# A change to a kernel

A Trainium2 kernel in raw Bass. Each change is traced through the code before it is run; then its result is given, and at the end why.

## The inputs

From the reference program:

~~~python
kernel_name = 'mk_gnn_resnorm_d2_gnn_r32_e14e48'
~~~

The reference program's inputs, by name, type and shape:

~~~text
x: float32 [3125, 64]
src: int32 [100000]
dst: int32 [100000]
edge_attr_3: float32 [100000, 3]
edge_weight1: float32 [100000, 1]
L0_gnn_Wi: float32 [128, 64]
L0_gnn_bi: float32 [128]
L0_gnn_Wq: float32 [4, 128, 128]
L0_gnn_bq: float32 [4, 128]
L0_gnn_Wk: float32 [4, 128, 128]
L0_gnn_bk: float32 [4, 128]
L0_gnn_Wv: float32 [4, 128, 128]
L0_gnn_bv: float32 [4, 128]
L0_gnn_Ws: float32 [4, 128, 128]
L0_gnn_bs: float32 [4, 128]
L0_gnn_Wbeta: float32 [4, 1, 384]
L0_gnn_ln_g: float32 [4, 128]
L0_gnn_ln_b: float32 [4, 128]
L0_gnn_W1: float32 [4, 512, 128]
L0_gnn_b1: float32 [4, 512]
L0_gnn_W2: float32 [4, 128, 512]
L0_gnn_b2: float32 [4, 128]
L0_gnn_Wo: float32 [64, 128]
L0_gnn_bo: float32 [64]
L1_gnn_mw1: float32 [144, 128]
L1_gnn_mb1: float32 [128]
L1_gnn_mw2: float32 [128, 64]
L1_gnn_mb2: float32 [64]
L1_gnn_uw1: float32 [128, 64]
L1_gnn_ub1: float32 [64]
L1_gnn_uw2: float32 [64, 64]
L1_gnn_ub2: float32 [64]
L1_gnn_ln_g: float32 [64]
L1_gnn_ln_b: float32 [64]
~~~

## The kernel

This version passes the check below. Parts that the changes do not touch are left out, as marked.

~~~python
from contextlib import ExitStack
import numpy as np
import concourse.bass as bass
from concourse import mybir
F32 = mybir.dt.float32
BF16 = mybir.dt.bfloat16
I32 = mybir.dt.int32
ALU = mybir.AluOpType
ACT = mybir.ActivationFunctionType
X = mybir.AxisListType.X
P = 128
N = 3125
E = 100000
L = 4
HEADS, DH = 8, 16
HID = HEADS * DH
NB = -(-N // P)
NPAD = NB * P
TILES = -(-E // P) + 2
SUPERS = (-(-E // P) + NB - 1 + NB) // 2 + 1
CH = 16
RING = 4
CHUNKS = RING * (-(-2 * SUPERS // (RING * CH)))
V = CHUNKS * CH
VC = -(-V // P)
TURNS = CHUNKS // RING
G = 4
NG = CH // G
VW = DH + 1
KVW = HID + HEADS * VW
BW = 5
NI = NB // BW
BIG = 1.0e30
START = (RING - 1) * NG + 1
NBASIS = 16
QS, BAND = 2 * HID, KVW
VEC0 = {"w0": 0, "w1": 128, "w2": 256, "g": 384, "b": 512, "b2": 640, "qs": 768, "kv": 1024}
# ... lines 38 to 41 left out
def build_program(nc, a, out):
    with ExitStack() as ctx:
        def sb(name, shape, dt=F32):
            return ctx.enter_context(nc.sbuf_tensor(name, shape, dt))
        def sem(name):
            return ctx.enter_context(nc.semaphore(name))
        def sems(name, n):
            return [sem(f"{name}{k}") for k in range(n)]
        bank = [ctx.enter_context(nc.psum_tensor(f"bank{k}", [P, 512], F32)) for k in range(8)]
        kv_table = nc.dram_tensor("kv_table", [NPAD, KVW], F32, kind="Internal").ap()
        src_table = nc.dram_tensor("src_table", [NPAD, HID], F32, kind="Internal").ap()
        flat_dst = nc.dram_tensor("flat_dst", [VC * P * P + P], F32, kind="Internal").ap()
        flat_rst = nc.dram_tensor("flat_rst", [VC * P * P + P], BF16, kind="Internal").ap()
        flat_len = nc.dram_tensor("flat_len", [VC * P * P], F32, kind="Internal").ap()
        flat_blk = nc.dram_tensor("flat_blk", [VC * P], I32, kind="Internal").ap()
        ident = sb("ident", [P, P])
        iota = sb("iota", [P, P])
        place = sb("place", [P, 2, VC])
        centers = sb("centers", [NBASIS, 1])
        ones = sb("ones", [P, P])
        h = sb("h", [P, NB, HID])
        xn = sb("xn", [P, NB, 64])
        qs = sb("qs", [P, NB, QS])
        acc = sb("acc", [P, NB, HEADS * VW])
# ... lines 66 to 77 left out
        w_2 = sb("w_2", [P, 4, HID])
        vec0 = sb("vec0", [P, VEC0_W])
# ... lines 80 to 88 left out
        flat_slots = slots[:, :, :, :].rearrange("p a c k -> p (a c k)")
# ... lines 90 to 105 left out
        scale = sb("scale", [P, HEADS])
        rbf = resets[0:NBASIS, :, :, :].rearrange("p a c e -> p (a c e)")[:, 0:4 * CH * P].bitcast(F32)\
            .rearrange("p (a k) -> p a k", a=2)
        at = [0]
        def node_tile(width):
            s = at[0]
            at[0] += width
            assert at[0] <= RING * CH * KVW
            return flat_slots[:, s:s + width]
        tsrc = node_tile(BW * P).rearrange("p (b k) -> p b k", b=BW)
        hT = node_tile(BW * P)
        kvst = node_tile(BW * KVW).rearrange("p (b k) -> p b k", b=BW)
        g1 = node_tile(4 * BW * P).rearrange("p (f k) -> p f k", f=4)
        at[0] = BW * P * 2
        o_t = node_tile(BW * P).rearrange("p (b k) -> p b k", b=BW)
        at[0] = BW * P * 2 + BW * KVW + 4 * BW * P
        t1 = node_tile(BW * P).rearrange("p (b k) -> p b k", b=BW)
        t2 = node_tile(BW * P).rearrange("p (b k) -> p b k", b=BW)
        dx = node_tile(BW * P).rearrange("p (b k) -> p b k", b=BW)
        den = sb("den", [P, BW, HEADS])
        rden = sb("rden", [P, BW, HEADS])
        st = [sb(f"st{k}", [P, BW]) for k in range(7)]
        su_f = flat_slots[:, 0:TILES]
        su_i = flat_slots[:, TILES:2 * TILES].bitcast(I32)
# ... lines 130 to 154 left out
        t_in, t_ps, t_out = sem("t_in"), sem("t_ps"), sem("t_out")
        m_ps, m_ev, ffn_ps, ffn_act = sem("m_ps"), sem("m_ev"), sem("ffn_ps"), sem("ffn_act")
        h_new, a_ps, a_ev, tab_out, post = sem("h_new"), sem("a_ps"), sem("a_ev"), sem("tab_out"), sem("post")
        act_req, act_ans = sem("act_req"), sem("act_ans")
        node_done, acc_zero = sem("node_done"), sem("acc_zero")
        idx_in = sems("idx_in", RING)
        kv_in = [sems(f"kv_in{k}_", NG) for k in range(RING)]
        slot_free = [sems(f"slot_free{k}_", NG) for k in range(RING)]
# ... lines 163 to 170 left out
        ex_done, ex_turned, w_done = sem("ex_done"), sem("ex_turned"), sem("w_done")
        acc_scaled, acc_done = sem("acc_scaled"), sem("acc_done")
        len_in, sq_done, rbf_done = sems("len_in", 2), sem("sq_done"), sem("rbf_done")
        silu_done, one_set = sem("silu_done"), sem("one_set")
        tab_free, out_free = sem("tab_free"), sem("out_free")
        out_ready, out_sent = sem("out_ready"), sem("out_sent")
        counted = [a_ev, a_ps, acc_done, acc_scaled, acc_zero, act_ans, act_req,
                   alpha_done, alpha_turned, arg_done, b_done, bwd_one, bwd_two, carries_packed,
                   carry_set, cols_copied, cols_turned, ex_done, ex_turned, f_done, ffn_act,
                   ffn_ps, fwd_one, fwd_two, gap_done, h_new, m_ev, m_ps,
                   max_done, node_done, oh_copied, oh_made, oh_turned, one_set, out_free,
                   out_ready, post, q_spread, rbf_done, rcol_done, rows_copied, rows_turned,
                   scale_done, shift_done, shift_spread, silu_done, spread_used, sq_done, t_in,
                   t_out, t_ps, tab_free, w_done,
                   *[s for ring in slot_free for s in ring]]
        LN_A, LN_B = NI + 2 * NI * L, NI + 2 * NI * L + 2 * NI
        N_CONST = 14
        def bc(ap, n):
            return ap.unsqueeze(1).to_broadcast([ap.shape[0], n, ap.shape[1]])
        def bcl(ap, n):
            return ap.unsqueeze(len(ap.shape)).to_broadcast([*ap.shape, n])
        def loaded(c, engine):
# ... lines 193 to 198 left out
        def _(sp):
# ... lines 200 to 224 left out
            def stage_indices(k, l, i):
                c = RING * i + k
                sp.wait_ge(spread_used, START + NG * (l * CHUNKS + c - RING + 1))
                sp.dma_start(idx[:, k, :], src_e[:, bass.ds(c * CH, CH)]).then_inc(idx_in[k], 16)
            sp.wait_ge(su_done, VC * 2)
            with sp.Fori(0, L) as l:
                sp.wait_ge(h_new, START + NI * (l + 1))
                for dst, name in ((w_qs, "w_qs"), (w_kv, "w_kv"), (w_1, "w_1"), (b_1, "b_1")):
                    sp.dma_start(dst[:, :], a[name][bass.ds(l * P, P), :]).then_inc(ld_layer, 16)
                sp.dma_start(w_2[:, :, :].rearrange("p a b -> p (a b)"), a["w_2"][bass.ds(l * P, P), :]).then_inc(ld_layer, 16)
                sp.dma_start(vec0[:, :], a["vec0"][bass.ds(l, 1), :].to_broadcast([P, VEC0_W])).then_inc(ld_layer, 16)
                with sp.Fori(0, NI) as i:
                    sp.wait_ge(a_ev, START + 2 * BW * (l * NI + i + 1))
                    sp.dma_start(kv_table[bass.ds(i * BW * P, BW * P), :].rearrange("(b p) k -> p b k", p=P),
                                 kvst).then_inc(tab_out, 16)
                    sp.wait_ge(tab_out, 16 * (l * NI + i + 1))
                    sp.sem_inc(tab_free, 1)
                with sp.Fori(0, TURNS) as i:
                    for k in range(RING):
                        stage_indices(k, l, i)
            with sp.Fori(0, NI) as i:
                sp.wait_ge(a_ev, START + 2 * BW * (L * NI + i + 1))
                sp.dma_start(src_table[bass.ds(i * BW * P, BW * P), :].rearrange("(b p) k -> p b k", p=P),
                             kvst[:, :, 0:HID]).then_inc(tab_out, 16)
                sp.wait_ge(tab_out, 16 * (L * NI + i + 1))
                sp.sem_inc(tab_free, 1)
            with sp.Fori(0, TURNS) as i:
                for k in range(RING):
                    stage_indices(k, L, i)
            with sp.Fori(0, NI - 1) as i:
                sp.wait_ge(out_ready, START + i + 1)
                sp.dma_start(out[bass.ds(i * BW * P, BW * P), :].rearrange("(b p) k -> p b k", p=P),
                             dx[:, :, 0:64]).then_inc(out_sent, 16)
                sp.wait_ge(out_sent, 16 * (i + 1))
                sp.sem_inc(out_free, 1)
# ... lines 260 to 298 left out
        def _(act):
            def turned(n):
                act.wait_ge(t_ps, START + n + 1)
                act.copy(hT[:, 0:4 * P], bank[0][:, :]).then_inc(t_out, 1)
                act.copy(hT[:, 4 * P:BW * P], bank[1][:, 0:P]).then_inc(t_out, 1)
# ... lines 304 to 307 left out
            def attend_step(l, i, k, ahead):
                g = l * CHUNKS + RING * i + k
                act.wait_ge(rows_turned, START + g + 1)
                act.wait_ge(f_done, START + g)
                act.wait_ge(gap_done, START + g)
                act.copy(f_in[:, :, :, 1:CH + 1], bank[5][0:1, 0:2 * P].rearrange("p (a h t) -> p a h t", a=2, t=CH))\
                    .then_inc(rows_copied, 1)
                act.wait_ge(b_done, START + g)
                act.copy(b_in[:, :, :, 0:CH], bank[5][0:1, 2 * P:4 * P].rearrange("p (a h t) -> p a h t", a=2, t=CH))\
                    .then_inc(rows_copied, 1)
                if ahead:
                    copy_onehots(g + 1, 0)
                    copy_onehots(g + 1, 1)
                act.wait_ge(cols_turned, START + g + 1)
                act.wait_ge(bwd_two, START + g)
                act.copy(icol[:, :], bank[5][:, 0:2]).then_inc(cols_copied, 1)
                act.wait_ge(shift_spread, START + g + 1)
                act.wait_ge(acc_scaled, START + g)
                act.activation(scale[:, :], bank[5][:, 8:16], ACT.Exp, scale=0.25).then_inc(scale_done, 1)
                act.wait_ge(arg_done, START + g + 1)
                act.wait_ge(ex_turned, START + g)
                act.activation(ex[:, :], bwd[:, :], ACT.Exp, scale=0.25).then_inc(ex_done, 1)
                if ahead:
                    copy_onehots(g + 1, 2)
                    copy_onehots(g + 1, 3)
            def load_lengths(c, k):
                act.wait_ge(q_spread, START + NG * (L * CHUNKS + c - 1))
                act.dma_start(rbf[:, k % 2, :],
                              flat_len[bass.ds(c * CH * P, CH * P)].rearrange("(a b) -> a b", a=1)
                              .to_broadcast([NBASIS, CH * P])).then_inc(len_in[k % 2], 16)
# ... lines 338 to 350 left out
            def silu(g, k, j):
                act.wait_ge(spread_used, START + NG * g + j + 1)
                s = slots[:, k, j * G:(j + 1) * G, HID:2 * HID]
                act.activation(s, s, ACT.Silu).then_inc(silu_done, 1)
            act.wait_ge(ld_const, 16 * 13)
            with act.Fori(0, NI) as i:
                turned(i)
                act.wait_ge(post, START + i + 1)
                act.activation(h[:, bass.ds(i * BW, BW), :], t1, ACT.Gelu).then_inc(h_new, 1)
            with act.Fori(0, L) as l:
                act.wait_ge(h_new, START + NI * (l + 1))
                with act.Fori(0, NI) as i:
                    n = NI + 2 * NI * l + i
                    act.wait_ge(t_ps, START + n)
                    act.copy(tsrc, h[:, bass.ds(i * BW, BW), :]).then_inc(t_in, 1)
                    turned(n)
                for j in range(NG):
# ... lines 368 to 370 left out
                        attend_step(l, i, k, True)
                for k in range(RING):
                    attend_step(l, TURNS - 1, k, k < RING - 1)
                with act.Fori(0, NI) as i:
                    act.wait_ge(act_req, START + 2 * (l * NI + i) + 1)
                    act.activation(st[1][:, :], st[0][:, :], ACT.Sigmoid).then_inc(act_ans, 1)
                    act.wait_ge(act_req, START + 2 * (l * NI + i) + 2)
                    act.activation(st[4][:, :], st[3][:, :], ACT.Sqrt).then_inc(act_ans, 1)
                    turned(NI + 2 * NI * l + NI + i)
                    for f in range(4):
                        for s in range(2):
                            act.wait_ge(ffn_ps, START + 8 * (l * NI + i) + 2 * f + s + 1)
                            act.activation(g1[:, f, s * 320:(s + 1) * 320], bank[2 + (2 * f + s) % 4][:, 0:320], ACT.Gelu,
                                           bias=b_1[:, f:f + 1]).then_inc(ffn_act, 1)
            act.wait_ge(h_new, START + NI * (L + 1))
            with act.Fori(0, NI) as i:
                act.wait_ge(t_ps, START + LN_A + 2 * i)
                act.copy(tsrc, h[:, bass.ds(i * BW, BW), :]).then_inc(t_in, 1)
                turned(LN_A + 2 * i)
                act.wait_ge(act_req, START + 2 * L * NI + i + 1)
                act.activation(st[4][:, :], st[3][:, :], ACT.Sqrt).then_inc(act_ans, 1)
                turned(LN_A + 2 * i + 1)
            load_lengths(0, 0)
            with act.Fori(0, TURNS - 1) as i:
# ... lines 395 to 398 left out
            with act.Fori(0, NI) as i:
                turned(LN_B + 3 * i)
                turned(LN_B + 3 * i + 1)
                act.wait_ge(act_req, START + 2 * L * NI + NI + 3 * i + 1)
                act.wait_ge(t_ps, START + LN_B + 3 * i + 2)
                act.activation(tsrc[:, :, 0:64], t1[:, :, 0:64], ACT.Silu).then_inc(t_in, 1)
                turned(LN_B + 3 * i + 2)
                for k in range(2):
                    act.wait_ge(act_req, START + 2 * L * NI + NI + 3 * i + 2 + k)
                    act.activation(st[4][:, :], st[3][:, :], ACT.Sqrt).then_inc(act_ans, 1)
        @block.tensor
        def _(pe):
            def turn_blocks(n):
                pe.wait_ge(t_in, START + n + 1)
                pe.wait_ge(t_out, START + 2 * n)
                for b in range(BW):
                    mm = pe.transpose(bank[b // 4][:, (b % 4) * P:(b % 4 + 1) * P], tsrc[:, b, :], ident[:, :])
                mm.then_inc(t_ps, 1)
            def times(n, m, weights, width, K=P):
                pe.wait_ge(t_out, START + 2 * n + 2)
                pe.wait_ge(m_ev, START + m)
# ... lines 420 to 448 left out
            def block_numbers(c):
                return loaded(c, mybir.EngineType.PE)
# ... lines 451 to 455 left out
            def attend_step(l, i, k, ahead):
                c = RING * i + k
                g = l * CHUNKS + c
                n, kn = g + 1, (k + 1) % RING
                pe.wait_ge(fwd_one, START + g + 1)
                pe.wait_ge(bwd_one, START + g + 1)
                pe.wait_ge(scale_done, START + g)
                for m, col in enumerate((fwd[:, P - 1:P], rcol[:, 0:1], bwd[:, 0:1], rcol[:, 1:2])):
                    mm = pe.transpose(bank[5][0:1, m * P:(m + 1) * P], col, ident[:, :])
                mm.then_inc(rows_turned, 1)
                if ahead:
                    blocks = block_numbers(c + 1)
                    turn(n, kn, 0)
                    turn(n, kn, 1)
                pe.wait_ge(carries_packed, START + 2 * g + 2)
                pe.wait_ge(rows_copied, START + 2 * g + 2)
                pe.matmul(bank[5][:, 0:1], c_row[:, 0, :], ones[0:1, 0:1], start=True, stop=True)
                pe.matmul(bank[5][:, 1:2], c_row[:, 1, :], ones[0:1, 0:1], start=True, stop=True)\
                    .then_inc(cols_turned, 1)
                if ahead:
                    rows(n, kn, 0, blocks)
                pe.wait_ge(shift_done, START + g + 1)
                pe.wait_ge(cols_copied, START + g + 1)
                pe.matmul(bank[5][:, 8:16], oh[:, k % 2, 0, :], shift[:, :], start=True, stop=True)\
                    .then_inc(shift_spread, 1)
                if ahead:
                    turn(n, kn, 2)
                    rows(n, kn, 1, blocks)
                pe.wait_ge(ex_done, START + g + 1)
                pe.transpose(bank[4][:, P:2 * P], ex[:, :], ident[:, :]).then_inc(ex_turned, 1)
                if ahead:
                    turn(n, kn, 3)
                    rows(n, kn, 2, blocks)
                add_up(g, k, 0, HEADS * VW, w_done, g)
                add_up(g, k, 1, HEADS * VW, w_done, g)
                if ahead:
                    rows(n, kn, 3, blocks)
                add_up(g, k, 2, HEADS * VW, w_done, g)
                add_up(g, k, 3, HEADS * VW, w_done, g)
                if ahead:
                    turn_alpha(n)
# ... lines 497 to 503 left out
            def message_step(i, k, ahead):
                c = RING * i + k
                g = L * CHUNKS + c
                n, kn = g + 1, (k + 1) % RING
                if ahead:
                    blocks = block_numbers(c + 1)
                    turn(n, kn, 0)
                    turn(n, kn, 1)
                    pe.wait_ge(rbf_done, START + c + 2)
                for j in range(NG):
                    add_up(g, k, j, HID + 1, silu_done, c)
                    if ahead:
                        rows(n, kn, j, blocks, c)
                        if j + 2 < NG:
                            turn(n, kn, j + 2)
# ... lines 519 to 532 left out
            with pe.Fori(0, L) as l:
# ... lines 534 to 551 left out
                with pe.Fori(0, NI) as i:
                    n = NI + 2 * NI * l + NI + i
                    r = l * NI + i
                    turn_blocks(n)
                    pe.wait_ge(t_out, START + 2 * n + 2)
                    for f in range(4):
                        for s in range(2):
                            k = 2 * f + s
                            pe.wait_ge(ffn_act, START + 8 * r + max(k - 3, 0))
                            pe.matmul(bank[2 + k % 4][:, 0:320], w_1[:, f * HID:(f + 1) * HID], hT[:, s * 320:(s + 1) * 320],
                                      start=True, stop=True).then_inc(ffn_ps, 1)
                    pe.wait_ge(ffn_act, START + 8 * r + 8)
                    pe.wait_ge(m_ev, START + NI + r)
                    for b in range(BW):
                        for f in range(4):
                            mm = pe.matmul(bank[6 + b // 4][:, (b % 4) * P:(b % 4 + 1) * P], g1[:, f, b * P:(b + 1) * P],
                                           w_2[:, f, :], start=(f == 0), stop=(f == 3))
                    mm.then_inc(m_ps, 1)
            M0 = NI + NI * L
            with pe.Fori(0, NI) as i:
                turn_blocks(LN_A + 2 * i)
                times(LN_A + 2 * i, M0 + i, w_o[:, :], 64)
                turn_blocks(LN_A + 2 * i + 1)
                pe.wait_ge(t_out, START + 2 * (LN_A + 2 * i + 1) + 2)
                for b in range(BW):
                    pe.wait_ge(a_ev, START + 2 * BW * (L * NI + i) + max(2 * b - 2, 0))
                    pe.matmul(bank[4 + b % 2][:, 0:2 * HID], hT[0:64, b * P:(b + 1) * P], m_1[:, :], start=True, stop=True)\
                        .then_inc(a_ps, 1)
# ... lines 580 to 592 left out
        def _(dve):
            class Steps:
                def __init__(self, s, base=0):
                    self.s, self.base, self.n = s, base, 0
                def __call__(self, ins):
                    self.n += 1
                    ins.then_inc(self.s, 1)
                    dve.wait_ge(self.s, self.base + self.n)
            step = Steps(su_step, 0)
            dve.memset(ones[:, :], 1.0)
            dve.memset(row[:, :, :], 0.0)
            dve.memset(shift[:, :], 0.0)
            dve.memset(f_in[:, :, :, :], -BIG)
            dve.memset(b_in[:, :, :, :], -BIG)
# ... lines 607 to 674 left out
            with dve.Fori(0, NI) as i:
# ... lines 676 to 683 left out
                dve.wait_ge(node_done, START + i + 1)
                dve.tensor_copy(st[5][:, :], ones[:, 0:BW]).then_inc(post, 1)
            def norm(step, width, request):
                y, z = t1[:, :, 0:width], t2[:, :, 0:width]
                step(dve.tensor_reduce(st[2][:, :], y, axis=X, op=ALU.add))
                step(dve.tensor_scalar(st[2][:, :], st[2][:, :], 1.0 / width, None, ALU.mult))
                step(dve.tensor_tensor(y, y, bcl(st[2][:, :], width), ALU.subtract))
                step(dve.tensor_tensor(z, y, y, ALU.mult))
                step(dve.tensor_reduce(st[5][:, :], z, axis=X, op=ALU.add))
                dve.tensor_scalar(st[3][:, :], st[5][:, :], 1.0 / width, 1e-5, ALU.mult, ALU.add).then_inc(act_req, 1)
                dve.wait_ge(act_ans, START + request)
                step(dve.reciprocal(st[6][:, :], st[4][:, :]))
                step(dve.tensor_tensor(y, y, bcl(st[6][:, :], width), ALU.mult))
            def onehots(g, k, c, half):
                H = CH // 2
                dve.tensor_tensor(oh[:, k % 2, half * H:(half + 1) * H, :], bc(iota[:, :], H),
                                  bcl(rel_e[:, bass.ds(c * CH + half * H, H)], P), ALU.is_equal).then_inc(oh_made, 1)
            def add_part(g, turn, k, s, blocks, width):
                dve.wait_ge(slot_free[k][s // 2], START + turn + 1)
                dve.wait_ge(acc_done, START + (CH // 2) * g + s)
                a_s, o = acc[:, blocks[s], 0:width], s % 2 * HEADS * VW
                dve.tensor_tensor(a_s, a_s, bank[6 + s // 2 % 2][:, o:o + width], ALU.add).then_inc(acc_done, 1)
            def block_numbers(c):
                return loaded(c, mybir.EngineType.DVE)
# ... lines 708 to 800 left out
            def message_step(i, k, ahead):
                c = RING * i + k
                turn = L * TURNS + i
                g = L * CHUNKS + c
                n, kn, turn_n = g + 1, (k + 1) % RING, turn + (k + 1) // RING
                if ahead:
                    onehots(n, kn, c + 1, 0)
                    onehots(n, kn, c + 1, 1)
                blocks = block_numbers(c)
                for j in range(NG):
                    add_part(g, turn, k, 2 * j, blocks, HID + 1)
                    if ahead:
                        messages(n, turn_n, kn, j)
                    add_part(g, turn, k, 2 * j + 1, blocks, HID + 1)
            with dve.Fori(0, L) as l:
                with dve.Fori(0, NI) as i:
                    ga = l * NI + i
                    dve.wait_ge(ld_layer, 96 * (l + 1))
                    dve.wait_ge(tab_free, START + ga)
                    for b in range(BW):
                        dve.wait_ge(a_ps, START + 2 * BW * ga + 2 * b + 1)
                        dve.tensor_tensor(qs[:, i * BW + b, :], bank[2 + b % 2][:, 0:QS], vec0[:, VEC0["qs"]:VEC0["qs"] + QS],
                                          ALU.add).then_inc(a_ev, 1)
                        dve.wait_ge(a_ps, START + 2 * BW * ga + 2 * b + 2)
                        dve.tensor_tensor(kvst[:, b, :], bank[4 + b % 2][:, 0:BAND], vec0[:, VEC0["kv"]:VEC0["kv"] + BAND],
                                          ALU.add).then_inc(a_ev, 1)
                dve.wait_ge(a_ev, START + 2 * BW * NI * (l + 1))
                dve.memset(f_out[:, :, :], -BIG).then_inc(node_done, 1)
                dve.memset(acc[:, :, :], 0.0).then_inc(acc_zero, 1)
                dve.wait_ge(acc_zero, START + l + 1)
                onehots(l * CHUNKS, 0, 0, 0)
                dve.wait_ge(node_done, START + NI + l + 1)
# ... lines 833 to 838 left out
                        attend_step(l, i, k, True)
                for k in range(RING):
                    attend_step(l, TURNS - 1, k, k < RING - 1)
                with dve.Fori(0, NI) as i:
                    r = l * NI + i
                    dve.wait_ge(acc_done, START + (CH // 2) * CHUNKS * (l + 1))
                    K = 25
                    step = Steps(post, START + NI + K * r)
                    bs = bass.ds(i * BW, BW)
                    a5 = acc[:, bs, :].rearrange("p b (h k) -> p b h k", h=HEADS)
                    xr = qs[:, bs, HID:2 * HID]
                    v = lambda name: bc(vec0[:, VEC0[name]:VEC0[name] + P], BW)
                    step(dve.tensor_scalar(den[:, :, :], a5[:, :, :, DH], 1e-16, None, ALU.add))
                    step(dve.reciprocal(rden[:, :, :], den[:, :, :]))
                    for b in range(BW):
                        step(dve.tensor_tensor(o_t[:, b, :].rearrange("p (h k) -> p h k", h=HEADS),
                                               acc[:, i * BW + b, :].rearrange("p (h k) -> p h k", h=HEADS)[:, :, 0:DH],
                                               bcl(rden[:, b, :], DH), ALU.mult))
                    step(dve.tensor_tensor(dx[:, :, :], o_t, xr, ALU.subtract))
                    step(dve.tensor_tensor(t1, o_t, v("w0"), ALU.mult))
                    step(dve.tensor_tensor(t2[:, :, :], xr, v("w1"), ALU.mult))
                    step(dve.tensor_tensor(t1, t1, t2[:, :, :], ALU.add))
                    step(dve.tensor_tensor(t2[:, :, :], dx[:, :, :], v("w2"), ALU.mult))
                    step(dve.tensor_tensor(t1, t1, t2[:, :, :], ALU.add))
                    dve.tensor_reduce(st[0][:, :], t1, axis=X, op=ALU.add).then_inc(act_req, 1)
                    dve.wait_ge(act_ans, START + 2 * r + 1)
                    step(dve.tensor_tensor(t2[:, :, :], dx[:, :, :], bcl(st[1][:, :], P), ALU.mult))
                    step(dve.tensor_tensor(t1, o_t, t2[:, :, :], ALU.subtract))
                    step(dve.tensor_tensor(t1, t1, h[:, bs, :], ALU.add))
                    norm(step, HID, 2 * r + 2)
                    step(dve.tensor_tensor(t1, t1, v("g"), ALU.mult))
                    assert step.n == K - 1 - 0, step.n
                    dve.wait_ge(t_ps, START + NI + 2 * NI * l + NI + i)
                    dve.tensor_tensor(tsrc, t1, v("b"), ALU.add).then_inc(t_in, 1)
                    dve.wait_ge(t_in, START + NI + 2 * NI * l + NI + i + 1)
                    step(dve.tensor_tensor(t2[:, :, :], tsrc, v("b2"), ALU.add))
                    dve.wait_ge(m_ps, START + NI + r + 1)
                    dve.tensor_tensor(h[:, bass.ds(i * BW, 4), :], bank[6][:, :].rearrange("p (b k) -> p b k", b=4), t2[:, 0:4, :],
                                      ALU.add).then_inc(m_ev, 1)
                    dve.tensor_tensor(h[:, i * BW + 4, :], bank[7][:, 0:P], t2[:, 4, :], ALU.add).then_inc(h_new, 1)
                    dve.wait_ge(m_ev, START + NI + r + 1)
                    dve.wait_ge(h_new, START + NI * (l + 1) + i + 1)
            P0 = NI + 25 * NI * L
            v1 = lambda name, w=64: bc(vec1[:, VEC1[name]:VEC1[name] + w], BW)
            with dve.Fori(0, NI) as i:
                bs = bass.ds(i * BW, BW)
                K = 11
                step = Steps(post, START + P0 + K * i)
                y = t1[:, :, 0:64]
                dve.wait_ge(m_ps, START + NI + NI * L + i + 1)
                step(dve.tensor_tensor(t1[:, 0:4, 0:64], bank[2][:, :].rearrange("p (b k) -> p b k", b=4)[:, :, 0:64],
                                       bc(vec1[:, VEC1["bo"]:VEC1["bo"] + 64], 4), ALU.add))
                dve.tensor_tensor(t1[:, 4, 0:64], bank[3][:, 0:64], vec1[:, VEC1["bo"]:VEC1["bo"] + 64], ALU.add).then_inc(m_ev, 1)
                dve.wait_ge(m_ev, START + NI + NI * L + i + 1)
                step(dve.tensor_tensor(y, y, xn[:, bs, :], ALU.add))
                norm(step, 64, 2 * L * NI + i + 1)
                step(dve.tensor_scalar(xn[:, bs, :], y, 0.0, None, ALU.add))
                dve.wait_ge(t_ps, START + LN_A + 2 * i + 1)
                dve.tensor_copy(tsrc[:, :, 0:64], y).then_inc(t_in, 1)
                step(dve.tensor_copy(st[5][:, :], ones[:, 0:BW]))
                assert step.n == K, step.n
                dve.wait_ge(tab_free, START + L * NI + i)
                for b in range(BW):
                    dve.wait_ge(a_ps, START + 2 * BW * L * NI + BW * i + b + 1)
                    dve.tensor_tensor(qs[:, i * BW + b, 0:HID], bank[4 + b % 2][:, HID:2 * HID],
                                      vec1[:, VEC1["mb1"]:VEC1["mb1"] + HID], ALU.add).then_inc(a_ev, 1)
                    dve.tensor_copy(kvst[:, b, 0:HID], bank[4 + b % 2][:, 0:HID]).then_inc(a_ev, 1)
            dve.wait_ge(tab_out, 16 * NI * (L + 1))
            dve.wait_ge(a_ev, START + 2 * BW * NI * (L + 1))
            dve.memset(slots[:, :, :, 2 * HID:2 * HID + 1], 1.0).then_inc(one_set, 1)
            dve.memset(acc[:, :, :], 0.0).then_inc(acc_zero, 1)
            dve.wait_ge(one_set, START + 1)
            dve.wait_ge(acc_zero, START + L + 1)
            onehots(L * CHUNKS, 0, 0, 0)
            onehots(L * CHUNKS, 0, 0, 1)
# ... lines 914 to 917 left out
                    message_step(i, k, True)
            for k in range(RING):
                message_step(TURNS - 1, k, k < RING - 1)
            P1 = P0 + 11 * NI
            dve.wait_ge(acc_done, START + (CH // 2) * CHUNKS * (L + 1))
            with dve.Fori(0, NI) as i:
                bs = bass.ds(i * BW, BW)
                K = 26
                step = Steps(post, START + P1 + K * i)
                M1 = NI + NI * L + NI + 3 * i
                T1 = LN_B + 3 * i
                R1 = 2 * L * NI + NI + 3 * i
                Q1 = 2 * L * NI + NI + 2 * i
                cnt = acc[:, bs, HID]
                step(dve.tensor_scalar(st[0][:, :], cnt, 1.0, None, ALU.max))
                step(dve.reciprocal(st[1][:, :], st[0][:, :]))
                step(dve.tensor_tensor(st[2][:, :], cnt, st[1][:, :], ALU.mult))
                dve.wait_ge(t_ps, START + T1)
                dve.tensor_tensor(tsrc, acc[:, bs, 0:HID], bcl(st[1][:, :], HID), ALU.mult).then_inc(t_in, 1)
                step(dve.tensor_tensor(t2[:, :, 0:64], v1("mb2"), bcl(st[2][:, :], 64), ALU.mult))
                def evac(m, other4, other1, out4, out1):
# ... lines 939 to 960 left out
RBF_WIDTH = (10.0 / (NBASIS - 1)) * 0.5
RBF_SCALE = -1.0 / (2.0 * RBF_WIDTH ** 2)
def lay_out(inp):
# ... lines 964 to 973 left out
    T = lambda w: w.transpose(0, 2, 1)
# ... lines 975 to 987 left out
    a["iota"] = np.tile(np.arange(P, dtype=np.float32), (P, 1))
# ... lines 989 to 992 left out
def kernel(**inputs):
# ... lines 994 to 998 left out
    aps = {k: nc.dram_tensor(f"in_{k}", v.shape, mybir.dt.from_np(v.dtype), kind="ExternalInput").ap() for k, v in laid.items()}
    out = nc.dram_tensor("out_0", (N, 64), F32, kind="ExternalOutput").ap()
# ... lines 1001 to 1004 left out
~~~

## The check

Each version is built for the chip and then run in the instruction-level simulator with its race detector on. The run must end, and the outputs must be finite and agree with the reference within bounds. A version can fail by a data race, a semaphore race, a deadlock, NaN or inf, wrong values, a read of memory that it has not written, or a refusal by the build. The simulator fills memory that was never written with NaN and refuses most reads of bytes that still belong to an earlier tile.

## Change 1, to the kernel above

~~~diff
--- before.py
+++ after.py
@@ -56,6 +56,7 @@
         flat_blk = nc.dram_tensor("flat_blk", [VC * P], I32, kind="Internal").ap()
         ident = sb("ident", [P, P])
         iota = sb("iota", [P, P])
+        eps = sb("eps", [P, 1])
         place = sb("place", [P, 2, VC])
         centers = sb("centers", [NBASIS, 1])
         ones = sb("ones", [P, P])
@@ -112,18 +113,19 @@
             at[0] += width
             assert at[0] <= RING * CH * KVW
             return flat_slots[:, s:s + width]
-        tsrc = node_tile(BW * P).rearrange("p (b k) -> p b k", b=BW)
+        def rows_of(n, width=P):
+            return node_tile(n * width).rearrange("p (b k) -> p b k", b=n)
+        tsrc = rows_of(BW)
         hT = node_tile(BW * P)
-        kvst = node_tile(BW * KVW).rearrange("p (b k) -> p b k", b=BW)
+        junk = flat_slots[:, at[0]:at[0] + 2 * NB * P].rearrange("p (b k) -> p b k", k=P)
+        kvst = rows_of(NB, KVW)
+        t1, t2, dx = rows_of(BW), rows_of(BW), rows_of(BW)
         g1 = node_tile(4 * BW * P).rearrange("p (f k) -> p f k", f=4)
-        at[0] = BW * P * 2
-        o_t = node_tile(BW * P).rearrange("p (b k) -> p b k", b=BW)
-        at[0] = BW * P * 2 + BW * KVW + 4 * BW * P
-        t1 = node_tile(BW * P).rearrange("p (b k) -> p b k", b=BW)
-        t2 = node_tile(BW * P).rearrange("p (b k) -> p b k", b=BW)
-        dx = node_tile(BW * P).rearrange("p (b k) -> p b k", b=BW)
-        den = sb("den", [P, BW, HEADS])
-        rden = sb("rden", [P, BW, HEADS])
+        o_all = rows_of(NB)
+        w02, w12 = node_tile(P), node_tile(P)
+        den, rden = node_tile(NB * HEADS), node_tile(NB * HEADS)
+        logit = rows_of(2, NB)
+        beta = node_tile(NB)
         st = [sb(f"st{k}", [P, BW]) for k in range(7)]
         su_f = flat_slots[:, 0:TILES]
         su_i = flat_slots[:, TILES:2 * TILES].bitcast(I32)
@@ -156,6 +158,7 @@
         m_ps, m_ev, ffn_ps, ffn_act = sem("m_ps"), sem("m_ev"), sem("ffn_ps"), sem("ffn_act")
         h_new, a_ps, a_ev, tab_out, post = sem("h_new"), sem("a_ps"), sem("a_ev"), sem("tab_out"), sem("post")
         act_req, act_ans = sem("act_req"), sem("act_ans")
+        sums_ready, squared, squares_ready, h_kept = sem("sums_ready"), sem("squared"), sem("squares_ready"), sem("h_kept")
         node_done, acc_zero = sem("node_done"), sem("acc_zero")
         idx_in = sems("idx_in", RING)
         kv_in = [sems(f"kv_in{k}_", NG) for k in range(RING)]
@@ -172,16 +175,16 @@
         acc_scaled, acc_done = sem("acc_scaled"), sem("acc_done")
         len_in, sq_done, rbf_done = sems("len_in", 2), sem("sq_done"), sem("rbf_done")
         silu_done, one_set = sem("silu_done"), sem("one_set")
-        tab_free, out_free = sem("tab_free"), sem("out_free")
+        out_free = sem("out_free")
         out_ready, out_sent = sem("out_ready"), sem("out_sent")
-        counted = [a_ev, a_ps, acc_done, acc_scaled, acc_zero, act_ans, act_req,
+        counted = [sums_ready, squared, squares_ready, h_kept, a_ev, a_ps, acc_done, acc_scaled, acc_zero, act_ans, act_req,
                    alpha_done, alpha_turned, arg_done, b_done, bwd_one, bwd_two, carries_packed,
                    carry_set, cols_copied, cols_turned, ex_done, ex_turned, f_done, ffn_act,
                    ffn_ps, fwd_one, fwd_two, gap_done, h_new, m_ev, m_ps,
                    max_done, node_done, oh_copied, oh_made, oh_turned, one_set, out_free,
                    out_ready, post, q_spread, rbf_done, rcol_done, rows_copied, rows_turned,
                    scale_done, shift_done, shift_spread, silu_done, spread_used, sq_done, t_in,
-                   t_out, t_ps, tab_free, w_done,
+                   t_out, t_ps, w_done,
                    *[s for ring in slot_free for s in ring]]
         LN_A, LN_B = NI + 2 * NI * L, NI + 2 * NI * L + 2 * NI
         N_CONST = 14
@@ -236,18 +239,14 @@
                 with sp.Fori(0, NI) as i:
                     sp.wait_ge(a_ev, START + 2 * BW * (l * NI + i + 1))
                     sp.dma_start(kv_table[bass.ds(i * BW * P, BW * P), :].rearrange("(b p) k -> p b k", p=P),
-                                 kvst).then_inc(tab_out, 16)
-                    sp.wait_ge(tab_out, 16 * (l * NI + i + 1))
-                    sp.sem_inc(tab_free, 1)
+                                 kvst[:, bass.ds(i * BW, BW), :]).then_inc(tab_out, 16)
                 with sp.Fori(0, TURNS) as i:
                     for k in range(RING):
                         stage_indices(k, l, i)
             with sp.Fori(0, NI) as i:
                 sp.wait_ge(a_ev, START + 2 * BW * (L * NI + i + 1))
                 sp.dma_start(src_table[bass.ds(i * BW * P, BW * P), :].rearrange("(b p) k -> p b k", p=P),
-                             kvst[:, :, 0:HID]).then_inc(tab_out, 16)
-                sp.wait_ge(tab_out, 16 * (L * NI + i + 1))
-                sp.sem_inc(tab_free, 1)
+                             kvst[:, bass.ds(i * BW, BW), 0:HID]).then_inc(tab_out, 16)
             with sp.Fori(0, TURNS) as i:
                 for k in range(RING):
                     stage_indices(k, L, i)
@@ -352,6 +351,8 @@
                 act.wait_ge(spread_used, START + NG * g + j + 1)
                 s = slots[:, k, j * G:(j + 1) * G, HID:2 * HID]
                 act.activation(s, s, ACT.Silu).then_inc(silu_done, 1)
+            def deviation(out, width):
+                return act.activation(out[:, :], st[5][:, :], ACT.Sqrt, bias=eps[:, 0:1], scale=1.0 / width)
             act.wait_ge(ld_const, 16 * 13)
             with act.Fori(0, NI) as i:
                 turned(i)
@@ -371,11 +372,19 @@
                         attend_step(l, i, k, True)
                 for k in range(RING):
                     attend_step(l, TURNS - 1, k, k < RING - 1)
+                act.wait_ge(act_req, START + l + 1)
+                act.activation(beta[:, :], logit[:, 0, :], ACT.Sigmoid).then_inc(act_ans, 1)
                 with act.Fori(0, NI) as i:
-                    act.wait_ge(act_req, START + 2 * (l * NI + i) + 1)
-                    act.activation(st[1][:, :], st[0][:, :], ACT.Sigmoid).then_inc(act_ans, 1)
-                    act.wait_ge(act_req, START + 2 * (l * NI + i) + 2)
-                    act.activation(st[4][:, :], st[3][:, :], ACT.Sqrt).then_inc(act_ans, 1)
+                    r = l * NI + i
+                    act.wait_ge(sums_ready, START + r + 1)
+                    for b in range(BW):
+                        sq = act.activation(t2[:, b, :], t1[:, b, :], ACT.Square, bias=st[2][:, b:b + 1],
+                                            accum_out=st[5][:, b:b + 1])
+                    sq.then_inc(squared, 1)
+                    act.wait_ge(squared, START + r + 1)
+                    deviation(st[3], HID).then_inc(squares_ready, 1)
+                    act.wait_ge(t_in, START + NI + 2 * NI * l + NI + i + 1)
+                    act.copy(h[:, bass.ds(i * BW, BW), :], tsrc).then_inc(h_kept, 1)
                     turned(NI + 2 * NI * l + NI + i)
                     for f in range(4):
                         for s in range(2):
@@ -387,8 +396,8 @@
                 act.wait_ge(t_ps, START + LN_A + 2 * i)
                 act.copy(tsrc, h[:, bass.ds(i * BW, BW), :]).then_inc(t_in, 1)
                 turned(LN_A + 2 * i)
-                act.wait_ge(act_req, START + 2 * L * NI + i + 1)
-                act.activation(st[4][:, :], st[3][:, :], ACT.Sqrt).then_inc(act_ans, 1)
+                act.wait_ge(act_req, START + L + i + 1)
+                deviation(st[4], 64).then_inc(act_ans, 1)
                 turned(LN_A + 2 * i + 1)
             load_lengths(0, 0)
             with act.Fori(0, TURNS - 1) as i:
@@ -399,13 +408,13 @@
             with act.Fori(0, NI) as i:
                 turned(LN_B + 3 * i)
                 turned(LN_B + 3 * i + 1)
-                act.wait_ge(act_req, START + 2 * L * NI + NI + 3 * i + 1)
+                act.wait_ge(act_req, START + L + NI + 3 * i + 1)
                 act.wait_ge(t_ps, START + LN_B + 3 * i + 2)
                 act.activation(tsrc[:, :, 0:64], t1[:, :, 0:64], ACT.Silu).then_inc(t_in, 1)
                 turned(LN_B + 3 * i + 2)
                 for k in range(2):
-                    act.wait_ge(act_req, START + 2 * L * NI + NI + 3 * i + 2 + k)
-                    act.activation(st[4][:, :], st[3][:, :], ACT.Sqrt).then_inc(act_ans, 1)
+                    act.wait_ge(act_req, START + L + NI + 3 * i + 2 + k)
+                    deviation(st[4], 64).then_inc(act_ans, 1)
         @block.tensor
         def _(pe):
             def turn_blocks(n):
@@ -563,9 +572,10 @@
                     pe.wait_ge(ffn_act, START + 8 * r + 8)
                     pe.wait_ge(m_ev, START + NI + r)
                     for b in range(BW):
+                        o = bank[6 + b // 4][:, (b % 4) * P:(b % 4 + 1) * P]
                         for f in range(4):
-                            mm = pe.matmul(bank[6 + b // 4][:, (b % 4) * P:(b % 4 + 1) * P], g1[:, f, b * P:(b + 1) * P],
-                                           w_2[:, f, :], start=(f == 0), stop=(f == 3))
+                            pe.matmul(o, g1[:, f, b * P:(b + 1) * P], w_2[:, f, :], start=(f == 0), stop=False)
+                        mm = pe.matmul(o, ones[0:1, :], vec0[0:1, VEC0["b2"]:VEC0["b2"] + P], start=False, stop=True)
                     mm.then_inc(m_ps, 1)
             M0 = NI + NI * L
             with pe.Fori(0, NI) as i:
@@ -600,6 +610,7 @@
                     dve.wait_ge(self.s, self.base + self.n)
             step = Steps(su_step, 0)
             dve.memset(ones[:, :], 1.0)
+            dve.memset(eps[:, :], 1e-5)
             dve.memset(row[:, :, :], 0.0)
             dve.memset(shift[:, :], 0.0)
             dve.memset(f_in[:, :, :, :], -BIG)
@@ -689,8 +700,7 @@
                 step(dve.tensor_scalar(st[2][:, :], st[2][:, :], 1.0 / width, None, ALU.mult))
                 step(dve.tensor_tensor(y, y, bcl(st[2][:, :], width), ALU.subtract))
                 step(dve.tensor_tensor(z, y, y, ALU.mult))
-                step(dve.tensor_reduce(st[5][:, :], z, axis=X, op=ALU.add))
-                dve.tensor_scalar(st[3][:, :], st[5][:, :], 1.0 / width, 1e-5, ALU.mult, ALU.add).then_inc(act_req, 1)
+                dve.tensor_reduce(st[5][:, :], z, axis=X, op=ALU.add).then_inc(act_req, 1)
                 dve.wait_ge(act_ans, START + request)
                 step(dve.reciprocal(st[6][:, :], st[4][:, :]))
                 step(dve.tensor_tensor(y, y, bcl(st[6][:, :], width), ALU.mult))
@@ -812,17 +822,18 @@
                     if ahead:
                         messages(n, turn_n, kn, j)
                     add_part(g, turn, k, 2 * j + 1, blocks, HID + 1)
+            K_MIX, K_NORM, K_OUT = 4, 5, 10
+            KL = K_MIX + K_NORM * NI
             with dve.Fori(0, L) as l:
                 with dve.Fori(0, NI) as i:
                     ga = l * NI + i
                     dve.wait_ge(ld_layer, 96 * (l + 1))
-                    dve.wait_ge(tab_free, START + ga)
                     for b in range(BW):
                         dve.wait_ge(a_ps, START + 2 * BW * ga + 2 * b + 1)
                         dve.tensor_tensor(qs[:, i * BW + b, :], bank[2 + b % 2][:, 0:QS], vec0[:, VEC0["qs"]:VEC0["qs"] + QS],
                                           ALU.add).then_inc(a_ev, 1)
                         dve.wait_ge(a_ps, START + 2 * BW * ga + 2 * b + 2)
-                        dve.tensor_tensor(kvst[:, b, :], bank[4 + b % 2][:, 0:BAND], vec0[:, VEC0["kv"]:VEC0["kv"] + BAND],
+                        dve.tensor_tensor(kvst[:, i * BW + b, :], bank[4 + b % 2][:, 0:BAND], vec0[:, VEC0["kv"]:VEC0["kv"] + BAND],
                                           ALU.add).then_inc(a_ev, 1)
                 dve.wait_ge(a_ev, START + 2 * BW * NI * (l + 1))
                 dve.memset(f_out[:, :, :], -BIG).then_inc(node_done, 1)
@@ -839,50 +850,70 @@
                         attend_step(l, i, k, True)
                 for k in range(RING):
                     attend_step(l, TURNS - 1, k, k < RING - 1)
-                with dve.Fori(0, NI) as i:
-                    r = l * NI + i
-                    dve.wait_ge(acc_done, START + (CH // 2) * CHUNKS * (l + 1))
-                    K = 25
-                    step = Steps(post, START + NI + K * r)
+                dve.wait_ge(acc_done, START + (CH // 2) * CHUNKS * (l + 1))
+                step = Steps(post, START + NI + KL * l)
+                w = lambda name: vec0[:, VEC0[name]:VEC0[name] + P]
+                dve.tensor_tensor(w02, w("w0"), w("w2"), ALU.add)
+                dve.tensor_tensor(w12, w("w1"), w("w2"), ALU.subtract)
+                rows17 = acc[:, :, :].rearrange("p b (h k) -> p (b h) k", h=HEADS)
+                step(dve.tensor_scalar(den, rows17[:, :, DH], 1e-16, None, ALU.add))
+                step(dve.reciprocal(rden, den))
+                step(dve.tensor_tensor(o_all.rearrange("p b (h d) -> p (b h) d", h=HEADS), rows17[:, :, 0:DH], bcl(rden, DH),
+                                       ALU.mult))
+                for b in range(NB):
+                    dve.scalar_tensor_tensor(out=junk[:, b, :], in0=o_all[:, b, :], scalar=1.0, in1=w02,
+                                             op0=ALU.mult, op1=ALU.mult, accum_out=logit[:, 0, b:b + 1])
+                for b in range(NB):
+                    ins = dve.scalar_tensor_tensor(out=junk[:, NB + b, :], in0=qs[:, b, HID:2 * HID], scalar=1.0, in1=w12,
+                                                   op0=ALU.mult, op1=ALU.mult, accum_out=logit[:, 1, b:b + 1])
+                step(ins)
+                dve.tensor_tensor(logit[:, 0, :], logit[:, 0, :], logit[:, 1, :], ALU.add).then_inc(act_req, 1)
+                assert step.n == K_MIX, step.n
+                def mix_and_norm(i, r, update):
+                    step = Steps(post, START + NI + KL * l + K_MIX + K_NORM * i)
                     bs = bass.ds(i * BW, BW)
-                    a5 = acc[:, bs, :].rearrange("p b (h k) -> p b h k", h=HEADS)
-                    xr = qs[:, bs, HID:2 * HID]
-                    v = lambda name: bc(vec0[:, VEC0[name]:VEC0[name] + P], BW)
-                    step(dve.tensor_scalar(den[:, :, :], a5[:, :, :, DH], 1e-16, None, ALU.add))
-                    step(dve.reciprocal(rden[:, :, :], den[:, :, :]))
+                    dve.wait_ge(t_in, START + NI + 2 * NI * l + NI + i)
+                    step(dve.tensor_tensor(dx, qs[:, bs, HID:2 * HID], o_all[:, bs, :], ALU.subtract))
+                    dve.wait_ge(squares_ready, START + r)
+                    step(dve.tensor_tensor(t1, o_all[:, bs, :], h[:, bs, :], ALU.add))
+                    dve.wait_ge(act_ans, START + l + 1)
                     for b in range(BW):
-                        step(dve.tensor_tensor(o_t[:, b, :].rearrange("p (h k) -> p h k", h=HEADS),
-                                               acc[:, i * BW + b, :].rearrange("p (h k) -> p h k", h=HEADS)[:, :, 0:DH],
-                                               bcl(rden[:, b, :], DH), ALU.mult))
-                    step(dve.tensor_tensor(dx[:, :, :], o_t, xr, ALU.subtract))
-                    step(dve.tensor_tensor(t1, o_t, v("w0"), ALU.mult))
-                    step(dve.tensor_tensor(t2[:, :, :], xr, v("w1"), ALU.mult))
-                    step(dve.tensor_tensor(t1, t1, t2[:, :, :], ALU.add))
-                    step(dve.tensor_tensor(t2[:, :, :], dx[:, :, :], v("w2"), ALU.mult))
-                    step(dve.tensor_tensor(t1, t1, t2[:, :, :], ALU.add))
-                    dve.tensor_reduce(st[0][:, :], t1, axis=X, op=ALU.add).then_inc(act_req, 1)
-                    dve.wait_ge(act_ans, START + 2 * r + 1)
-                    step(dve.tensor_tensor(t2[:, :, :], dx[:, :, :], bcl(st[1][:, :], P), ALU.mult))
-                    step(dve.tensor_tensor(t1, o_t, t2[:, :, :], ALU.subtract))
-                    step(dve.tensor_tensor(t1, t1, h[:, bs, :], ALU.add))
-                    norm(step, HID, 2 * r + 2)
-                    step(dve.tensor_tensor(t1, t1, v("g"), ALU.mult))
-                    assert step.n == K - 1 - 0, step.n
+                        ins = dve.scalar_tensor_tensor(out=t1[:, b, :], in0=dx[:, b, :], scalar=beta[:, bass.ds(i * BW + b, 1)],
+                                                       in1=t1[:, b, :], op0=ALU.mult, op1=ALU.add,
+                                                       accum_out=st[4][:, b:b + 1])
+                    step(ins)
+                    dve.tensor_scalar(st[2][:, :], st[4][:, :], -1.0 / HID, None, ALU.mult).then_inc(sums_ready, 1)
+                    dve.wait_ge(sums_ready, START + r + 1)
+                    for b in range(BW):
+                        ins = dve.scalar_tensor_tensor(out=dx[:, b, :], in0=t1[:, b, :], scalar=st[2][:, b:b + 1], in1=w("g"),
+                                                       op0=ALU.add, op1=ALU.mult)
+                    step(ins)
+                    dve.wait_ge(squares_ready, START + r + 1)
+                    step(dve.reciprocal(st[6][:, :], st[3][:, :]))
                     dve.wait_ge(t_ps, START + NI + 2 * NI * l + NI + i)
-                    dve.tensor_tensor(tsrc, t1, v("b"), ALU.add).then_inc(t_in, 1)
-                    dve.wait_ge(t_in, START + NI + 2 * NI * l + NI + i + 1)
-                    step(dve.tensor_tensor(t2[:, :, :], tsrc, v("b2"), ALU.add))
+                    dve.wait_ge(h_kept, START + r)
+                    for b in range(BW):
+                        ins = dve.scalar_tensor_tensor(out=tsrc[:, b, :], in0=dx[:, b, :], scalar=st[6][:, b:b + 1], in1=w("b"),
+                                                       op0=ALU.mult, op1=ALU.add)
+                    ins.then_inc(t_in, 1)
+                    assert step.n == K_NORM, step.n
+                    if update:
+                        add_feed_forward(i - 1, r - 1)
+                def add_feed_forward(i, r):
                     dve.wait_ge(m_ps, START + NI + r + 1)
-                    dve.tensor_tensor(h[:, bass.ds(i * BW, 4), :], bank[6][:, :].rearrange("p (b k) -> p b k", b=4), t2[:, 0:4, :],
-                                      ALU.add).then_inc(m_ev, 1)
-                    dve.tensor_tensor(h[:, i * BW + 4, :], bank[7][:, 0:P], t2[:, 4, :], ALU.add).then_inc(h_new, 1)
-                    dve.wait_ge(m_ev, START + NI + r + 1)
-                    dve.wait_ge(h_new, START + NI * (l + 1) + i + 1)
-            P0 = NI + 25 * NI * L
+                    dve.wait_ge(h_kept, START + r + 1)
+                    h4, h1 = h[:, bass.ds(i * BW, 4), :], h[:, i * BW + 4, :]
+                    dve.tensor_tensor(h4, h4, bank[6][:, :].rearrange("p (b k) -> p b k", b=4), ALU.add).then_inc(m_ev, 1)
+                    dve.tensor_tensor(h1, h1, bank[7][:, 0:P], ALU.add).then_inc(h_new, 1)
+                mix_and_norm(0, l * NI, False)
+                with dve.Fori(1, NI) as i:
+                    mix_and_norm(i, l * NI + i, True)
+                add_feed_forward(NI - 1, l * NI + NI - 1)
+            P0 = NI + KL * L
             v1 = lambda name, w=64: bc(vec1[:, VEC1[name]:VEC1[name] + w], BW)
             with dve.Fori(0, NI) as i:
                 bs = bass.ds(i * BW, BW)
-                K = 11
+                K = K_OUT
                 step = Steps(post, START + P0 + K * i)
                 y = t1[:, :, 0:64]
                 dve.wait_ge(m_ps, START + NI + NI * L + i + 1)
@@ -891,18 +922,17 @@
                 dve.tensor_tensor(t1[:, 4, 0:64], bank[3][:, 0:64], vec1[:, VEC1["bo"]:VEC1["bo"] + 64], ALU.add).then_inc(m_ev, 1)
                 dve.wait_ge(m_ev, START + NI + NI * L + i + 1)
                 step(dve.tensor_tensor(y, y, xn[:, bs, :], ALU.add))
-                norm(step, 64, 2 * L * NI + i + 1)
+                norm(step, 64, L + i + 1)
                 step(dve.tensor_scalar(xn[:, bs, :], y, 0.0, None, ALU.add))
                 dve.wait_ge(t_ps, START + LN_A + 2 * i + 1)
                 dve.tensor_copy(tsrc[:, :, 0:64], y).then_inc(t_in, 1)
                 step(dve.tensor_copy(st[5][:, :], ones[:, 0:BW]))
                 assert step.n == K, step.n
-                dve.wait_ge(tab_free, START + L * NI + i)
                 for b in range(BW):
                     dve.wait_ge(a_ps, START + 2 * BW * L * NI + BW * i + b + 1)
                     dve.tensor_tensor(qs[:, i * BW + b, 0:HID], bank[4 + b % 2][:, HID:2 * HID],
                                       vec1[:, VEC1["mb1"]:VEC1["mb1"] + HID], ALU.add).then_inc(a_ev, 1)
-                    dve.tensor_copy(kvst[:, b, 0:HID], bank[4 + b % 2][:, 0:HID]).then_inc(a_ev, 1)
+                    dve.tensor_scalar(kvst[:, i * BW + b, 0:HID], bank[4 + b % 2][:, 0:HID], 0.0, None, ALU.add).then_inc(a_ev, 1)
             dve.wait_ge(tab_out, 16 * NI * (L + 1))
             dve.wait_ge(a_ev, START + 2 * BW * NI * (L + 1))
             dve.memset(slots[:, :, :, 2 * HID:2 * HID + 1], 1.0).then_inc(one_set, 1)
@@ -918,16 +948,15 @@
                     message_step(i, k, True)
             for k in range(RING):
                 message_step(TURNS - 1, k, k < RING - 1)
-            P1 = P0 + 11 * NI
+            P1 = P0 + K_OUT * NI
             dve.wait_ge(acc_done, START + (CH // 2) * CHUNKS * (L + 1))
             with dve.Fori(0, NI) as i:
                 bs = bass.ds(i * BW, BW)
-                K = 26
+                K = 24
+                Q1 = L + NI + 2 * i
                 step = Steps(post, START + P1 + K * i)
                 M1 = NI + NI * L + NI + 3 * i
                 T1 = LN_B + 3 * i
-                R1 = 2 * L * NI + NI + 3 * i
-                Q1 = 2 * L * NI + NI + 2 * i
                 cnt = acc[:, bs, HID]
                 step(dve.tensor_scalar(st[0][:, :], cnt, 1.0, None, ALU.max))
                 step(dve.reciprocal(st[1][:, :], st[0][:, :]))
~~~

### Trace

1. The diff, in order.
- `eps` [P,1] is added. The node tiles move inside `flat_slots`: `kvst` now holds all NB=25 blocks, `junk` overlays it, and `o_all`, `w02`, `w12`, `den`, `rden`, `logit`, `beta` are new slices.
- Semaphores `sums_ready`, `squared`, `squares_ready`, `h_kept` join `counted`; `tab_free` goes.
- SP drops its `tab_out` waits and the `tab_free` increments, and stores slices of `kvst`.
- ACT gains `deviation`, one Sigmoid per layer, Squares with `accum_out`, and a copy from `tsrc` back to `h`.
- PE adds a K=1 matmul of `ones` and `b2` into banks 6 and 7.
- DVE memsets `eps` and shortens `norm`. It mixes all blocks at once, then runs `mix_and_norm(i)` and, after it, `add_feed_forward(i - 1)`. The step constants change.

2. Do the slices fit? KVW = 128 + 8·17 = 264, so the limit is 4·16·264 = 16896 elements. `tsrc` and `hT` end at 1280, `kvst` (6600) at 7880, `t1`, `t2`, `dx` at 9800, `g1` at 12360, `o_all` at 15560, `w02`/`w12` at 15816, `den`/`rden` at 16216, `logit` at 16266, `beta` at 16291. `junk` takes 6400 of the 6600 elements of `kvst`. It fits, and the printed `assert` agrees.

3. Is `kvst` overwritten while its DMA still reads it? Within a layer each block `i * BW + b` is written once, so the `tab_free` wait is not needed for that. Against `junk` and the gathers into `slots`, the order can come from a wait on `tab_out` after the last store. The gather lines on GpSimd are left out, so whether they wait on it directly cannot be settled here. The diff names no change there, and `tab_free` no longer exists, so those lines do not use it. The final phase does print `dve.wait_ge(tab_out, 16 * NI * (L + 1))`, which is the full total, the only value that means all data landed.

4. Step counts. Mix: `den`, `rden`, `o_all`, `ins` make 4 = K_MIX. Norm: `dx`, `t1`, mix, centred `dx`, reciprocal make 5 = K_NORM. So KL = 4 + 25 = 29 and layer l starts at START+NI+29l. `norm` now has 6 steps, and the output loop has 2+6+2 = 10 = K_OUT. The last loop has two norms, each shorter by one: 26 becomes 24. All agree.

5. `act_req` and `act_ans`. The layers give one each, so layer l waits START+l+1. The LN_A loop uses START+L+i+1, and the last loop START+L+NI+3i+1 onwards. With L=4, NI=5 the LN_A values are START+5 to START+9, following the four layers' START+1 to START+4. Matched.

6. New legality questions. `ones[0:1, :]` with `vec0[0:1, ...]` has K=1, M=128, N=128, fp32, both operands at partition 0: a legal contraction into the open group. It comes with `start=False` directly after that group's own four matmuls, so the bits of its columns are set and it adds. Groups for b=0..3 share bank 6, and each `start` clears the bank's bits, but the previous group is already closed, so no partial sum is lost.
`vec0` is reloaded by SP only after `h_new` reaches START+NI·(l+2) in terms of the current l, which follows `m_ps`. So the moved read of `b2` ends first.

7. The DVE/ACT exchange in `mix_and_norm`. Is `t1` rewritten while ACT squares it? For r the write follows `dve.wait_ge(squares_ready, START + r)`, which ACT raises after the r−1 Squares. `st[2]` is written after the same wait. `st[5]` is reused by ACT only after the next `sums_ready`, which lies behind `squares_ready`. `st[3]` is read by the reciprocal, a step, before the next `sums_ready`. `dx` is rewritten after `t_in` from r−1. `tsrc` is rewritten after `t_ps` and `h_kept` from r−1. ACT's overwrite of `h` waits on `t_in`, which is after DVE's `t1` read of `h`. All closed.

8. Can the rotated loop deadlock? PE for r=1 waits on `m_ev` from `add_feed_forward(0)`, which DVE reaches after `mix_and_norm(1)`. That needs `squares_ready` START+2 from ACT. ACT reaches it after the eight Gelus for r=0, whose matmuls need only the first tile's `t_in`. For r=2 PE needs the r=1 update, which DVE issues after `mix_and_norm(2)`; again ACT needs only the r=1 Gelus. No cycle.

9. PSUM reuse between iterations: which increments guard banks 6 and 7? PE waits
`pe.wait_ge(m_ev, START + NI + r)`
and then writes bank 6 for b=0..3 and bank 7 for b=4. The readers are now
`dve.tensor_tensor(h4, h4, bank[6]..., ALU.add).then_inc(m_ev, 1)` and
`dve.tensor_tensor(h1, h1, bank[7][:, 0:P], ALU.add).then_inc(h_new, 1)`.
So `m_ev` marks only the end of the bank 6 read. The bank 7 read is issued later and raises `h_new`.

10. Does another wait carry the `h_new` read to PE? Formerly DVE issued `h1` at the end of iteration i, before it made the next `tsrc` and raised `t_in`; PE's `turn_blocks` waits on that `t_in`, so the bank 7 read was ordered. Now `h1` comes after that `t_in`.
Run layer 0, r=1. DVE does `mix_and_norm(1)`, ending with `t_in` = START+NI+NI+2, and only then `add_feed_forward(0)`. PE's waits for r=1: `t_in` START+12 (raised before `add_feed_forward(0)`), `t_out`, `ffn_act` START+16, `m_ev` START+6. ACT's share for r=1 depends on `sums_ready`, `t_in`, `t_ps`, `ffn_ps`, none raised by `h1`. Only `m_ev` START+6 comes from inside `add_feed_forward(0)`, and `h4` raises it before `h1` completes.

11. Does anything in engine order help? Queue order on DVE puts `h1` after `h4`, the wrong direction. PE runs 20 matmuls into bank 6 before bank 7, which is distance in time and not an order. PE's bank 7 write for r=1 is therefore unordered with DVE's bank 7 read for r=0, on the same columns 0..127 and all quadrants. The Trainium skill's PSUM page says the chip neither arbitrates nor stalls there, and that engines must be guarded by bank and quadrant.
The middle trip r=2 and the last trip r=4 repeat it. Between layers the pair is closed, because ACT waits for `h_new` START+NI·(l+2) before it fills `tsrc`.

12. Other places. `add_feed_forward` waits `h_kept` START+r+1 before it updates `h`, so ACT's copy is ordered with it. The last `h4` and `h1` precede the next layer's read through `h_new`, with `h4` ahead of `h1` in DVE's strict FIFO. `eps` is set in the DVE setup, before ACT's first `deviation`, which lies behind `sums_ready`.

13. Weighing: counts, space, operands and the deadlock question close; the `tab_out` order in the left-out gather lines stays open. The missing edge of steps 9 to 11 exists on every schedule from layer 0, r=1, whatever the timing. The race detector should report PE's write of `bank[7]` against DVE's read in `h1`. Values may well come out right in a timed run, but the forecast is a data race on that PSUM bank.

Verdict before the run: it fails with a data race (chance of passing: 6 in 100).

### Result

The version failed with a data race.

~~~text
PsumBankConflict: PSUM bank conflict (core 0): PE WRITE(bank7) and the earlier DVE READ(bank7) both use PSUM bank 7, partitions 0-31, and nothing orders them: the earlier instruction is DVE instruction #2217 and engine PE is only synchronized with DVE instructions through #2216.
Prior Instruction I-7936 : DVE TensorTensor out=[dt.float32@h_set:R[DVE_tmp_7943][[3200, 128], [1, 128]]] in=[dt.float32@h_set:R[DVE_tmp_7943][[3200, 128], [1, 128]], dt.float32@bank7_set:[[512, 128], [1, 128]]] op=AluOpType.add  update:S[h_new]++1
Current Instruction I-3924 :  PE Matmult out=[dt.float32@bank7_set:[[512, 128], [1, 128]]] in=[dt.float32@w_2_set:[[512, 128], [1, 128]], dt.float32@slots_set+10312:[[16896, 128], [1, 128]]] start_tensor_calc=True stop_tensor_calc=False tile_size=(128, 128) tile_position=(0, 0) 
~~~

## Trying a fix

Steps 9 to 11 found this. DVE #2217 is the `h1` add that reads `bank7` and raises `h_new`; #2216 is the `h4` add behind `m_ev`, the last one PE knows. PE's `w_2` matmul into `bank7` therefore needs a wait on `h_new`.

~~~diff
--- before.py
+++ after.py
@@ -572,4 +572,5 @@
                     pe.wait_ge(ffn_act, START + 8 * r + 8)
                     pe.wait_ge(m_ev, START + NI + r)
+                    pe.wait_ge(h_new, START + NI + r)
                     for b in range(BW):
                         o = bank[6 + b // 4][:, (b % 4) * P:(b % 4 + 1) * P]
~~~

`h_new` stands at START + NI after the input loop and gains one per `add_feed_forward`, so START + NI + r covers the `h1` read of r - 1 and is already met at r = 0. DVE raises it right after `m_ev`, with no PE work between, so no new cycle arises. No count or space changes. What remains is a second fault hidden behind this one, chiefly the order of `junk` and the gathers against the stores from `kvst`, which rests on left-out lines. Chance of passing: 85 in 100.

The patched version passed the check.

The pass confirms the missing edge and that the wait adds no deadlock; the patched version was not run on a chip. The patch cures the fault and keeps the whole change. Placed before `b` = 0, it also holds the bank 6 matmuls until `h1` ends, an overlap given up; a wait before `b` = 4 would suffice. In DVE's order `h_new` already covers `h4`, so the `m_ev` wait beside it is redundant.

## Why change 1 failed

The deciding rule is in the Trainium skill's PSUM page: two engines that use one bank and quadrant need a semaphore between them. Before the change, DVE issued `h1` before it raised the next `t_in`, which gave PE that order. The page gives error 1004 and wrong data if they overlap. Here 20 matmuls into bank 6 come first, so an overlap on a chip is possible but not likely; not run.

The trace in hindsight. The forecast was right, and steps 9 to 11 decided it and hold. Recounted: slice ends from 1280 to 16291, KL = 29, `norm` 6 steps, K_OUT 10, `t_in` START+12, `ffn_act` START+16, `m_ev` START+6. Step 3 rested on left-out gather lines and took their engine, GpSimd, on a guess. The 24 of step 4 rests on left-out lines of the last loop. The patched version differs by one PE wait, so its pass settles for the simulator the doubts over `tab_out`, deadlock and step counts; it settles nothing about the chip.

To carry over. When a software-pipelining change moves work behind the signal for the next tile or drops a wait, list each PSUM bank the other engine reuses and check that its remaining waits, directly or through a chain, cover the last access to that bank and quadrant, and not only a neighbouring bank's.
